# A change to a kernel

A Trainium2 kernel in Tile for eight cores. Each change is traced through the code before it is run; then its result is given, and at the end why.

## The inputs

From the reference program:

~~~python
kernel_name = 'mk_xattn_seq_d2_seqx_r8_cdd753'
~~~

The reference program's inputs, by name, type and shape, before any split over the cores:

~~~text
x: bfloat16 [8, 128, 256]
ctx_2048: bfloat16 [8, 128, 256]
L0_xattn_ln1_w: bfloat16 [256]
L0_xattn_ln1_b: bfloat16 [256]
L0_xattn_ln2_w: bfloat16 [256]
L0_xattn_ln2_b: bfloat16 [256]
L0_xattn_maa_x: bfloat16 [256]
L0_xattn_maa_w1: bfloat16 [256, 160]
L0_xattn_maa_w2: bfloat16 [5, 32, 256]
L0_xattn_maa_stack: bfloat16 [5, 256]
L0_xattn_time_decay: bfloat16 [256]
L0_xattn_decay_w1: bfloat16 [256, 64]
L0_xattn_decay_w2: bfloat16 [64, 256]
L0_xattn_faaaa: bfloat16 [32, 8]
L0_xattn_Wr: bfloat16 [256, 256]
L0_xattn_Wk: bfloat16 [256, 256]
L0_xattn_Wv: bfloat16 [256, 256]
L0_xattn_Wg: bfloat16 [256, 256]
L0_xattn_Wo: bfloat16 [256, 256]
L0_xattn_gn_w: bfloat16 [256]
L0_xattn_gn_b: bfloat16 [256]
L0_xattn_ffn_maa_k: bfloat16 [256]
L0_xattn_ffn_maa_r: bfloat16 [256]
L0_xattn_ffn_Wk: bfloat16 [256, 256]
L0_xattn_ffn_Wr: bfloat16 [256, 256]
L0_xattn_ffn_Wv: bfloat16 [256, 256]
L1_xattn_Wqkv0: bfloat16 [3072, 128]
L1_xattn_Wqkv1: bfloat16 [3072, 128]
L1_xattn_Winj0: bfloat16 [3072, 128]
L1_xattn_Winj1: bfloat16 [3072, 128]
L1_xattn_Wo: bfloat16 [128, 1024]
L1_xattn_bo: bfloat16 [128]
L1_xattn_r_w_bias: bfloat16 [16, 64]
~~~

## The kernel

This version passes the check below.

~~~python
from concourse import mybir
import concourse.bass as bass
from concourse.masks import make_identity
AF = mybir.ActivationFunctionType
ALU = mybir.AluOpType
AX = mybir.AxisListType
BF = mybir.dt.bfloat16
FH = mybir.dt.float16
F32 = mybir.dt.float32
ET = mybir.EngineType
def input_shard_spec():
    c = ("core_a", "core_b", "hbm")
    return {"x": (c, None, None), "ctx_2048": (c, None, None)}
def kernel(tc, ins, outs):
    with tc.sbuf_pool(name="sb", bufs=1) as sb, tc.psum_pool(name="ps", bufs=1) as ps:
        with tc.manual_schedule(engines={ET.PE, ET.Activation, ET.DVE, ET.Pool, ET.SP}):
            _body(tc, ins, outs, sb, ps)
def _body(tc, ins, outs, sb, ps):
    nc = tc.nc
    ins = {k: v[tuple(slice(None) for _ in v.shape)] for k, v in ins.items()}
    P0 = "L0_xattn_"
    P1 = "L1_xattn_"
    V, A, G, PE, SP = nc.vector, nc.scalar, nc.gpsimd, nc.tensor, nc.sync
    def T(shape, dt, name):
        return sb.tile(shape, dt, name=name)
    def bank(i, name, shape=None, dt=F32):
        shape = shape or (128, 512)
        return ps.tile(list(shape), dt, name=name, tag=f"b{i}")
    def mm(o, l, r, start=False, stop=False):
        PE.matmul(o, l, r, start=start, stop=stop, skip_group_check=True)
    def mms(lst, start=True, stop=True):
        n = len(lst)
        for i, (o, l, r) in enumerate(lst):
            mm(o, l, r, start and i == 0, stop and i == n - 1)
    def v2(ap):
        return ap.rearrange("p (a t) -> p a t", a=2)
    xin = ins["x"][0]
    ctx = ins["ctx_2048"][0]
    def load_vec(eng, name, src, n, dt=BF):
        t = T([128, n], dt, name)
        with nc.allow_non_contiguous_dma(reason="small vector"):
            eng.dma_start(out=t[:], in_=src.rearrange("(a p) -> p a", p=128))
        return t
    def load_T(name, src):
        r, c = src.shape
        t = T([128, c // 128, r], BF, name)
        SP.dma_start_transpose(t[:], src)
        return t
    dmy = T([128, 512], BF, "dmy")
    V.memset(dmy[:], 0.0)
    def fill(t, n, cols=512):
        for _ in range(n):
            mm(t[:, 0:cols], dmy[:, 0:128], dmy[:, 0:cols], True, True)
    A.preload_act_table(AF.Abs_reciprocal_sqrt)
    idf = T([128, 128], F32, "idf")
    make_identity(nc, idf[:])
    x = T([128, 256], BF, "x")
    SP.dma_start(out=x[:], in_=xin)
    mw1 = T([128, 2, 160], BF, "mw1")
    A.dma_start(out=mw1[:], in_=ins[P0 + "maa_w1"].rearrange("(a p) c -> p a c", p=128))
    ln1w = load_vec(SP, "ln1w", ins[P0 + "ln1_w"], 2)
    ln1b = load_vec(A, "ln1b", ins[P0 + "ln1_b"], 2)
    mxf = load_vec(G, "mxf", ins[P0 + "maa_x"], 2, F32)
    prev = T([128, 2, 2], BF, "prev")
    with nc.allow_non_contiguous_dma(reason="small vector"):
        G.dma_start(out=prev[:], in_=ctx[0:2].rearrange("r (a p) -> p r a", p=128))
    w2f = T([128, 256], BF, "w2f")
    G.dma_start(out=w2f[:], in_=ins[P0 + "maa_w2"][0:4].flatten_outer_dims())
    eps = T([128, 1], F32, "eps")
    V.memset(eps[:], 1e-5)
    xB = T([128, 128], FH, "xB")
    V.memset(xB[:], 0.0)
    V.memset(xB[32:33, :], 1.0)
    hsel = T([128, 16], BF, "hsel")
    with nc.allow_low_precision(reason="exact 0/1"):
        V.tensor_reduce(hsel[:], idf[:].rearrange("p (h d) -> p h d", d=8), AX.X, ALU.add)
    blk = T([128, 128], BF, "blk")
    V.tensor_copy(blk[:].rearrange("p (h d) -> p h d", d=8), hsel[:, :, None].to_broadcast([128, 16, 8]))
    idb = T([128, 128], BF, "idb")
    V.tensor_copy(idb[:], idf[:])
    Cm = T([128, 128], BF, "Cm")
    ob = T([128, 128], BF, "ob")
    idh = T([128, 128], FH, "idh")
    V.tensor_copy(idh[:], idf[:])
    w2B = T([128, 5, 256], BF, "w2B")
    V.memset(w2B[:], 0.0)
    msk = T([128, 4], F32, "msk")
    V.tensor_reduce(msk[:], idf[:].rearrange("p (f c) -> p f c", f=4), AX.X, ALU.add)
    R = T([128, 1032], BF, "R")
    A.activation(R[:, 0:1024].rearrange("p (d m) -> p d m", d=8), blk[:, None, :].to_broadcast([128, 8, 128]), AF.Copy, scale=-0.125)
    sel = T([128, 8, 128], BF, "sel")
    A.activation(sel[:].rearrange("p d (h k) -> p d h k", k=8),
                 idb[:].rearrange("p (h d) -> p d h", d=8)[:, :, :, None].to_broadcast([128, 8, 16, 8]), AF.Copy)
    dw1 = T([128, 2, 128], BF, "dw1")
    dw2 = T([128, 256], BF, "dw2")
    Cx = T([128, 2, 257], BF, "Cx")
    V.memset(ob[:], 0.0078125)
    wext = [T([128, 4, 128], F32, f"wext{i}") for i in range(2)]
    for i in range(2):
        V.memset(wext[i][:, :, 0:1], 0.0)
    WvT = load_T("WvT", ins[P0 + "Wv"])
    WkT = load_T("WkT", ins[P0 + "Wk"])
    WrT = load_T("WrT", ins[P0 + "Wr"])
    WgT = load_T("WgT", ins[P0 + "Wg"])
    G.dma_start(out=w2B[0:32, 4, :], in_=ins[P0 + "maa_w2"][4])
    G.dma_start(out=w2B[32:33, :, :], in_=ins[P0 + "maa_stack"].rearrange("(o f) e -> o f e", o=1))
    with nc.allow_non_contiguous_dma(reason="small rows"):
        G.dma_start(out=dw1[:, :, 0:64], in_=ins[P0 + "decay_w1"].rearrange("(a p) c -> p a c", p=128))
    G.dma_start(out=dw2[0:64, :], in_=ins[P0 + "decay_w2"])
    tdec = load_vec(G, "tdec", ins[P0 + "time_decay"], 2)
    s0 = T([128, 2, 8], BF, "s0")
    with nc.allow_non_contiguous_dma(reason="state"):
        G.dma_start(out=s0[:], in_=ctx[2:10, :].flatten().rearrange("(T p d) -> p T d", p=128, d=8))
    uvec = load_vec(G, "uvec", ins[P0 + "faaaa"].flatten(), 2, F32)
    W1o = T([128, 1024], BF, "W1o")
    G.dma_start(out=W1o[:], in_=ins[P1 + "Wo"])
    ln2w = load_vec(G, "ln2w", ins[P0 + "ln2_w"], 2)
    ln2b = load_vec(G, "ln2b", ins[P0 + "ln2_b"], 2)
    gnw = load_vec(G, "gnw", ins[P0 + "gn_w"], 2, F32)
    gnb = load_vec(G, "gnb", ins[P0 + "gn_b"], 2, F32)
    u = T([128, 256], BF, "u")
    G.dma_start(out=u[:], in_=ctx)
    fmk = load_vec(G, "fmk", ins[P0 + "ffn_maa_k"], 2)
    def load_n(name, src):
        t = T([128, 2, 256], BF, name)
        SP.dma_start(out=t[:], in_=src.rearrange("(c p) e -> p c e", p=128))
        return t
    Won = load_n("Won", ins[P0 + "Wo"])
    Frn = load_n("Frn", ins[P0 + "ffn_Wr"])
    Fvn = load_n("Fvn", ins[P0 + "ffn_Wv"])
    FkT = load_T("FkT", ins[P0 + "ffn_Wk"])
    Wi = [load_T(f"Wi{c}", ins[P1 + f"Winj{c}"]) for c in range(2)]
    Wq = [load_T("Wq0", ins[P1 + "Wqkv0"]), T([128, 1, 3072], BF, "Wq1")]
    for lo, hi in ((0, 2048), (2048, 3072)):
        SP.dma_start_transpose(Wq[1][:, :, lo:hi], ins[P1 + "Wqkv1"][lo:hi])
    pt = bank(0, "pt")
    fill(pt, 8)
    st = T([128, 6], F32, "st")
    mv = T([128, 2], F32, "mv")
    rs = T([128, 1], F32, "rs")
    V.tensor_scalar(R[:].rearrange("p (d r) -> p d r", r=129)[:, :, 0:128].rearrange("p d (h e) -> p d h e", e=8)[:, :, :, 0],
                    hsel[:, None, :].to_broadcast([128, 8, 16]), 0.875, None, ALU.mult)
    V.bn_stats(st[:], x[:])
    V.bn_aggr(mv[:], st[:])
    A.activation(rs[:], mv[:, 1:2], AF.Abs_reciprocal_sqrt, bias=eps[:])
    bc = T([128, 128], BF, "bc")
    V.scalar_tensor_tensor(bc[:], blk[:], -0.125, idb[:], ALU.mult, ALU.add)
    xh = T([128, 256], FH, "xh")
    V.tensor_scalar(xh[:], x[:], mv[:, 0:1], rs[:], ALU.subtract, ALU.mult)
    V.memset(dw1[:, :, 64:128], 0.0)
    V.memset(dw2[64:128, :], 0.0)
    xe = T([128, 2, 130], FH, "xe")
    V.tensor_copy(xe[:, :, 1], prev[:, 1, :])
    mB = T([128, 2, 160], FH, "mB")
    A.preload_act_table(AF.Exp)
    for e in range(2):
        A.activation(mB[:, e, :], mw1[:, e, :], AF.Copy, scale=mxf[:, e:e + 1])
    nm = T([128, 1], F32, "nm")
    A.activation(nm[:], mv[:, 0:1], AF.Copy, scale=-1.0)
    xc = T([128, 256], FH, "xc")
    A.activation(xc[:], x[:], AF.Identity, bias=nm[:])
    mms([(pt[:, e * 128:(e + 1) * 128], xh[:, e * 128:(e + 1) * 128], idh[:]) for e in range(2)])
    for e in range(2):
        V.tensor_scalar(xe[:, e, 2:130], pt[:, e * 128:(e + 1) * 128], ln1w[:, e:e + 1], ln1b[:, e:e + 1], ALU.mult, ALU.add)
    cur = [xe[:, e, 2:130] for e in range(2)]
    sx = T([128, 2, 128], FH, "sx")
    V.tensor_tensor(sx[:], xe[:, :, 1:129], xe[:, :, 2:130], ALU.subtract)
    pl = bank(1, "pl")
    fill(pl, 3, 256)
    ln = [(pl[0:(128, 32)[o], o * 128:(o + 1) * 128], w_[:, e, o * 128:min(160, o * 128 + 128)], s_[e])
          for w_, s_ in ((mw1, cur), (mB, [sx[:, 0, :], sx[:, 1, :]])) for o in range(2) for e in range(2)]
    mms(ln)
    xA = T([128, 128], FH, "xA")
    A.activation(xA[:], pl[:, 0:128], AF.Tanh)
    A.activation(xB[0:32, :], pl[0:32, 128:256], AF.Tanh)
    w2A = T([128, 4, 256], BF, "w2A")
    for f in (1, 2, 0, 3):
        V.tensor_scalar(w2A[:, f, :], w2f[:], msk[:, f:f + 1], None, ALU.mult)
    V.tensor_scalar(Cm[:], idf[:], -0.0078125, None, ALU.add)
    V.memset(Cx[:].rearrange("p a b -> p (a b)")[:, 128:385], -0.001953125)
    V.memset(Cx[:, :, 256:257], 0.001953125)
    for c in range(2):
        V.tensor_scalar(Cx[:, c, c * 128:(c + 1) * 128], idf[:], 0.5, -0.001953125, ALU.mult, ALU.add)
    pw = bank(0, "pw")
    mms([(pw[:, 0:128], dw1[:, e, :], cur[e]) for e in range(2)], stop=False)
    def feat(pf, WT, src, start, stop):
        mms([(pf[:, o * 128:(o + 1) * 128], WT[:, e, o * 128:(o + 1) * 128], src[e]) for o in range(2) for e in range(2)], start, stop)
    xm = {}
    def pm_mm(f, b):
        pm = bank(b, f"pm{f}")
        l = []
        for e in range(2):
            o = pm[:, e * 128:(e + 1) * 128]
            if f < 4:
                l.append((o, w2A[:, f, e * 128:(e + 1) * 128], xA[:]))
            l.append((o, w2B[:, f, e * 128:(e + 1) * 128], xB[:]))
        mms(l)
        return pm
    def xm_tt(f, pm):
        t = T([128, 2, 128], FH, f"xm{f}")
        V.tensor_tensor(t[:], v2(pm[:, 0:256]), sx[:], ALU.mult)
        xm[f] = [t[:, e, :] for e in range(2)]
    pvT = bank(5, "pvT")
    feat(pvT, WvT, cur, True, False)
    pm1 = pm_mm(1, 2)
    pm2 = pm_mm(2, 3)
    pm0 = pm_mm(0, 4)
    pkT = bank(6, "pkT")
    feat(pkT, WkT, cur, True, False)
    xm_tt(1, pm1)
    xm_tt(2, pm2)
    xm_tt(0, pm0)
    mms([(pw[:, 0:128], dw1[:, e, :], xm[1][e]) for e in range(2)], start=False)
    dwT = T([128, 128], FH, "dwT")
    A.activation(dwT[:], pw[:, 0:128], AF.Tanh)
    pm3 = pm_mm(3, 2)
    xm_tt(3, pm3)
    ae = [T([128, 8, 128], BF, f"ae{i}") for i in range(2)]
    for i in range(2):
        V.tensor_copy(ae[i][:, :, 0], s0[:, i, :])
    feat(pvT, WvT, xm[2], False, True)
    vT = T([128, 2, 128], FH, "vT")
    A.copy(vT[:], v2(pvT[:, 0:256]))
    blkU = T([128, 2, 128], BF, "blkU")
    for i in range(2):
        A.activation(blkU[:, i, :], blk[:], AF.Copy, scale=uvec[:, i:i + 1])
    pm4 = pm_mm(4, 4)
    xm_tt(4, pm4)
    feat(pkT, WkT, xm[0], False, True)
    kT = T([128, 2, 128], FH, "kT")
    V.tensor_copy(kT[:], v2(pkT[:, 0:256]))
    pw2 = bank(1, "pw2")
    mms([(pw2[:, i * 128:(i + 1) * 128], dw2[:, i * 128:(i + 1) * 128], dwT[:]) for i in range(2)])
    e1 = T([128, 2, 128], F32, "e1")
    A.activation(e1[:, 0, :], pw2[:, 0:128], AF.Exp, bias=tdec[:, 0:1])
    def vexp(c, b):
        Ti, dh = c // 2, c % 2
        pv = bank(b, f"pv{c}")
        mms([(pv[:, d * 128:(d + 1) * 128], sel[:, dh * 4 + d, :], vT[:, Ti, :]) for d in range(4)])
        return pv
    pv0 = vexp(0, 0)
    A.activation(wext[0][:, :, 1:128], e1[:, 0:1, 0:127].to_broadcast([128, 4, 127]), AF.Exp, scale=-1.0)
    pv1 = vexp(1, 3)
    prT = bank(7, "prT")
    feat(prT, WrT, cur, True, False)
    feat(prT, WrT, xm[3], False, True)
    V.tensor_tensor(ae[0][:, 0:4, 1:128], pv0[:].rearrange("p (d t) -> p d t", d=4)[:, :, 0:127],
                    kT[:, 0:1, 0:127].to_broadcast([128, 4, 127]), ALU.mult)
    ve = {}
    def ve_copy(c, pv):
        ve[c] = T([128, 4, 128], BF, f"ve{c}")
        A.copy(ve[c][:], pv[:].rearrange("p (d t) -> p d t", d=4))
    def ae_tt(eng, c):
        Ti, dh = c // 2, c % 2
        eng.tensor_tensor(ae[Ti][:, dh * 4:dh * 4 + 4, 1:128], ve[c][:, :, 0:127],
                          kT[:, Ti:Ti + 1, 0:127].to_broadcast([128, 4, 127]), ALU.mult)
    ve_copy(1, pv1)
    pv2 = vexp(2, 5)
    pv3 = vexp(3, 0)
    rT = T([128, 2, 128], BF, "rT")
    A.copy(rT[:], v2(prT[:, 0:256]))
    ve_copy(2, pv2)
    A.activation(e1[:, 1, :], pw2[:, 128:256], AF.Exp, bias=tdec[:, 1:2])
    A.activation(wext[1][:, :, 1:128], e1[:, 1:2, 0:127].to_broadcast([128, 4, 127]), AF.Exp, scale=-1.0)
    S = {}
    pr = {}
    def scan(c):
        Ti, dh = c // 2, c % 2
        S[c] = T([128, 4, 128], BF, f"S{c}")
        V.tensor_tensor_scan(S[c][:].rearrange("p a b -> p (a b)"), wext[Ti][:].rearrange("p a b -> p (a b)"),
                             ae[Ti][:, dh * 4:dh * 4 + 4, :].rearrange("p a b -> p (a b)"), 0.0, ALU.mult, ALU.add)
    def prod(c):
        pr[c] = T([128, 4, 128], BF, f"pr{c}")
        V.tensor_tensor(pr[c][:], S[c][:], rT[:, c // 2:c // 2 + 1, :].to_broadcast([128, 4, 128]), ALU.mult)
    patt = [bank(6 + i, f"patt{i}") for i in range(2)]
    def red(c):
        Ti, dh = c // 2, c % 2
        for d in range(4):
            o = (dh * 4 + d) * 128
            mm(patt[Ti][:, 0:128], R[:, o:o + 128], pr[c][:, d, :], start=(dh == 0 and d == 0), stop=(c == 3 and d == 3))
    ae_tt(G, 1)
    ae_tt(G, 2)
    scan(0)
    prod(0)
    pg = bank(2, "pg")
    feat(pg, WgT, cur, True, False)
    feat(pg, WgT, xm[4], False, True)
    ve_copy(3, pv3)
    rk = T([128, 2, 128], BF, "rk")
    G.tensor_tensor(rk[:], rT[:], kT[:], ALU.mult)
    ae_tt(G, 3)
    th = T([128, 256], F32, "th")
    A.activation(th[:], pg[:, 0:256], AF.Tanh, scale=0.5)
    A.preload_act_table(AF.Abs_reciprocal_sqrt)
    scan(1)
    scan(2)
    prod(1)
    prod(2)
    pn = [bank((1, 5)[i], f"pn{i}") for i in range(2)]
    pwo = [bank((0, 3)[e], f"pwo{e}") for e in range(2)]
    pFr = bank(4, "pFr")
    for e in range(2):
        mms([(pwo[e][:, 0:257], Won[:, c, e * 128:(e + 1) * 128], Cx[:, c, :]) for c in range(2)])
    def wT(pt_, Wn):
        mms([(pt_[:, (e * 2 + c) * 128:(e * 2 + c + 1) * 128], Wn[:, c, e * 128:(e + 1) * 128], idb[:]) for c in range(2) for e in range(2)])
    red(0)
    wT(pFr, Frn)
    pc = bank(5, "pc")
    mms([(pc[:, i * 128:(i + 1) * 128], blkU[:, i, :], rk[:, i, :]) for i in range(2)])
    cx = T([128, 2, 128], FH, "cx")
    A.copy(cx[:], v2(pc[:, 0:256]))
    cv = T([128, 2, 128], BF, "cv")
    G.tensor_tensor(cv[:], cx[:], vT[:], ALU.mult)
    fmr = load_vec(G, "fmr", ins[P0 + "ffn_maa_r"], 2)
    fk1 = T([128, 2, 256], BF, "fk1")
    G.tensor_tensor(fk1[:], FkT[:], fmk[:, :, None].to_broadcast([128, 2, 256]), ALU.mult)
    rwf = load_vec(G, "rwf", ins[P1 + "r_w_bias"].flatten(), 8, F32)
    bof = load_vec(G, "bof", ins[P1 + "bo"], 1, F32)
    xe2 = T([128, 2, 130], FH, "xe2")
    G.tensor_tensor(xe2[:, :, 1], prev[:, 0, :], ln2b[:], ALU.subtract)
    FrT = T([128, 2, 256], BF, "FrT")
    A.copy(FrT[:].rearrange("p a b -> p (a b)"), pFr[:])
    fr1 = T([128, 2, 256], BF, "fr1")
    G.tensor_tensor(fr1[:], FrT[:], fmr[:, :, None].to_broadcast([128, 2, 256]), ALU.mult)
    fill(pn[0], 2)
    red(1)
    red(2)
    fill(pn[0], 2)
    mm(patt[0][:, 0:128], bc[:], cv[:, 0, :], stop=True)
    mm(patt[1][:, 0:128], bc[:], cv[:, 1, :])
    WoW = [T([128, 2, 257], FH, f"WoW{i}") for i in range(2)]
    def wow(i, e):
        A.activation(WoW[i][:, e, :], pwo[e][:, 0:257], AF.Copy, scale=(gnw, gnb)[i][:, e:e + 1])
    sq = T([128, 2, 128], BF, "sq")
    rg = T([128, 2, 128], F32, "rg")
    pgn = T([128, 2, 128], F32, "pgn")
    agT = T([128, 2, 128], FH, "agT")
    g2T = T([128, 2, 128], FH, "g2T")
    def gn_var(i):
        A.activation(sq[:, i, :], patt[i][:, 0:128], AF.Square)
        mm(pn[i][:, 0:128], blk[:], sq[:, i, :], True, True)
        A.activation(rg[:, i, :], pn[i][:, 0:128], AF.Abs_reciprocal_sqrt, bias=eps[:], scale=0.125)
    def out_proj(i, e, t, stop=False):
        for o in range(2):
            mm(pxc[:, o * 128:(o + 1) * 128], WoW[i][:, e, o * 128:(o + 1) * 128], t)
        mm(px1[:, 0:256], t, WoW[i][:, e, 0:256])
        mm(px1[:, 0:256], t, WoW[i][:, e, 256:257].to_broadcast([128, 256]), stop=stop)
    def gn_out(i):
        V.tensor_tensor(agT[:, i, :], pgn[:, i, :], rg[:, i, :], ALU.mult)
        out_proj(0, i, agT[:, i, :], i == 1)
    scan(3)
    prod(3)
    wow(1, 0)
    wow(1, 1)
    gn_var(0)
    wow(0, 0)
    wow(0, 1)
    fill(pn[1], 1)
    red(3)
    px1 = bank(1, "px1")
    pxc = bank(4, "pxc")
    mms([(pxc[:, o * 128:(o + 1) * 128], xc[:, o * 128:(o + 1) * 128], idh[:]) for o in range(2)], stop=False)
    V.scalar_tensor_tensor(g2T[:].rearrange("p a b -> p (a b)"), th[:], 1.0, pg[:, 0:256], ALU.add, ALU.mult)
    V.tensor_tensor(pgn[:, 0, :], patt[0][:, 0:128], g2T[:, 0, :], ALU.mult)
    gn_var(1)
    mm(px1[:, 0:256], idb[:], x[:], start=True)
    WoC = T([128, 8, 128], FH, "WoC")
    pwc = [bank(6 + i, f"pwc{i}") for i in range(2)]
    def woc(i):
        for n in range(4):
            o = (i * 4 + n) * 128
            mm(pwc[i][:, n * 128:(n + 1) * 128], W1o[:, o:o + 128], Cm[:], n == 0, n == 3)
    for e in range(2):
        out_proj(1, e, g2T[:, e, :])
    gn_out(0)
    V.tensor_tensor(pgn[:, 1, :], patt[1][:, 0:128], g2T[:, 1, :], ALU.mult)
    woc(0)
    pFv = bank(0, "pFv")
    wT(pFv, Fvn)
    FvT = T([128, 2, 256], BF, "FvT")
    A.copy(FvT[:].rearrange("p a b -> p (a b)"), pFv[:])
    gn_out(1)
    V.tensor_copy(WoC[:, 0:4, :], pwc[0][:].rearrange("p (n o) -> p n o", n=4))
    woc(1)
    V.tensor_copy(WoC[:, 4:8, :], pwc[1][:].rearrange("p (n o) -> p n o", n=4))
    mxs = []
    for p in range(2):
        m = T([128, 2, 128], BF, f"mx{p}")
        G.memset(m[:], 0.0)
        mxs.append(m)
    v1 = T([128, 2, 16, 65], FH, "v1")
    G.memset(v1[:, :, :, 64:65], 1.0)
    hot = T([128, 128], BF, "hot")
    G.memset(hot[:], 0.0)
    G.memset(hot[0:1, :], 1.0)
    G.memset(hot[64:65, :], 1.0)
    def uc(c):
        return u[:, c * 128:(c + 1) * 128]
    pj = {}
    def qk_u(p, b=6):
        pj[p] = bank(b, f"pq{p}")
        l = []
        for w in range(2):
            o0 = w * 1024 + p * 128
            l += [(pj[p][:, w * 256 + c * 128:w * 256 + (c + 1) * 128], Wi[c][:, 0, o0:o0 + 128], uc(c)) for c in range(2)]
        mms(l, stop=False)
    sqx = T([128, 2, 128], BF, "sqx")
    rs2 = T([128, 128], F32, "rs2")
    A.activation(sqx[:], v2(pxc[:, 0:256]), AF.Square)
    pk = bank(3, "pk")
    prr = bank(5, "prr")
    mms([(pk[:, o * 128:(o + 1) * 128], FkT[:, e, o * 128:(o + 1) * 128], ln2b[:, e:e + 1].to_broadcast([128, 128])) for e in range(2) for o in range(2)], stop=False)
    mms([(prr[:, 0:256], ln2b[:, e:e + 1].to_broadcast([128, 128]), FrT[:, e, :]) for e in range(2)], stop=False)
    pvar = bank(2, "pvar")
    fill(pvar, 1)
    mms([(pvar[:, 0:128], ob[:], sqx[:, e, :]) for e in range(2)])
    A.activation(rs2[:], pvar[:, 0:128], AF.Abs_reciprocal_sqrt, bias=eps[:], scale=0.5)
    A.preload_act_table(AF.Exp)
    for e in range(2):
        V.scalar_tensor_tensor(xe2[:, e, 2:130], pxc[:, e * 128:(e + 1) * 128], ln2w[:, e:e + 1], rs2[:], ALU.mult, ALU.mult)
    cur2 = [xe2[:, e, 2:130] for e in range(2)]
    sx2 = T([128, 2, 128], FH, "sx2")
    V.tensor_tensor(sx2[:], xe2[:, :, 1:129], xe2[:, :, 2:130], ALU.subtract)
    fill(pvar, 2)
    mms([(pk[:, o * 128:(o + 1) * 128], FkT[:, e, o * 128:(o + 1) * 128], cur2[e]) for e in range(2) for o in range(2)], False, False)
    mms([(prr[:, 0:256], cur2[e], FrT[:, e, :]) for e in range(2)], False, False)
    mms([(pk[:, o * 128:(o + 1) * 128], fk1[:, e, o * 128:(o + 1) * 128], sx2[:, e, :]) for e in range(2) for o in range(2)], False, True)
    mms([(prr[:, 0:256], sx2[:, e, :], fr1[:, e, :]) for e in range(2)], False, True)
    kk = T([128, 2, 128], FH, "kk")
    r1 = T([128, 2, 128], FH, "r1")
    V.tensor_scalar(r1[:], v2(pk[:, 0:256]), 0.0, None, ALU.max)
    V.tensor_tensor(kk[:], r1[:], r1[:], ALU.mult)
    thr = T([128, 256], F32, "thr")
    A.activation(thr[:], prr[:, 0:256], AF.Tanh, scale=0.5)
    pq0 = [bank(6, "pq0"), bank(7, "pk0")]
    for w in range(2):
        mms([(pq0[w][:, c * 128:(c + 1) * 128], Wi[c][:, 0, w * 1024:w * 1024 + 128], uc(c)) for c in range(2)], stop=False)
    qk_u(1, 2)
    pkv = bank(4, "pkv")
    mms([(pkv[:, 0:256], kk[:, e, :], FvT[:, e, :]) for e in range(2)])
    pvv = {}
    def v_u(hf, c, b):
        pvv[hf, c] = bank(b, f"pvv{hf}{c}")
        o0 = 2048 + hf * 512
        mm(pvv[hf, c][:], uc(c), Wi[c][:, 0, o0:o0 + 512], start=True)
    v_u(0, 0, 3)
    v_u(0, 1, 5)
    tmp = T([128, 256], F32, "tmp")
    V.scalar_tensor_tensor(tmp[:], thr[:], 1.0, pkv[:, 0:256], ALU.add, ALU.mult)
    z = T([128, 256], FH, "z")
    V.scalar_tensor_tensor(z[:], tmp[:], 0.5, px1[:, 0:256], ALU.mult, ALU.add)
    zb = T([128, 256], FH, "zb")
    G.tensor_scalar(zb[:], z[:], bof[:], None, ALU.add)
    every = T([128, 8, 256], BF, "every")
    mine = T([128, 256], BF, "mine")
    def zc(c):
        return z[:, c * 128:(c + 1) * 128]
    qT, kT1 = {}, {}
    attn = T([128, 8, 2, 128], FH, "attn")
    attT = T([128, 8, 256], FH, "attT")
    def qk_z(p):
        l = []
        for w in range(2):
            o0 = w * 1024 + p * 128
            l += [(pj[p][:, w * 256 + c * 128:w * 256 + (c + 1) * 128], Wq[c][:, 0, o0:o0 + 128], zc(c)) for c in range(2)]
        mms(l, start=False)
    def q_evac(p):
        qT[p] = T([128, 256], FH, f"q{p}")
        A.activation(qT[p][:], pj[p][:, 0:256], AF.Identity, bias=rwf[:, p:p + 1])
    def k_evac(p):
        kT1[p] = T([128, 256], FH, f"k{p}")
        V.tensor_scalar(kT1[p][:], pj[p][:, 256:512], 0.125, None, ALU.mult)
    def v_z(hf, c):
        o0 = 2048 + hf * 512
        mm(pvv[hf, c][:], zc(c), Wq[c][:, 0, o0:o0 + 512], stop=True)
    def v_evac(hf, c):
        A.copy(v1[:, c, hf * 8:(hf + 1) * 8, 0:64], pvv[hf, c][:].rearrange("p (h d) -> p h d", d=64))
    s1b, s2b, po, mT, Pt, pmx, ptt = {}, {}, {}, {}, {}, {}, {}
    def s1(p):
        s1b[p] = [bank((4, 7)[par] if p == 1 else par, f"s1_{p}_{par}") for par in range(2)]
        for it in range(2):
            for par in range(2):
                r0 = par * 64
                mm(s1b[p][par][:, it * 256:(it + 1) * 256], qT[p][r0:r0 + 64, it * 128:(it + 1) * 128], kT1[p][r0:r0 + 64, :], it == 0, it == 1)
    def maxes(p):
        with nc.allow_low_precision(reason="max rounded to bf16"):
            for par in range(2):
                V.tensor_reduce(mxs[p % 2][:, :, 64 * par], s1b[p][par][:].rearrange("p (i j) -> p i j", i=2), AX.X, ALU.max, negate=True)
    def tm(p):
        pmx[p] = bank(2, f"pmx{p}", (128, 2, 128), BF)
        for it in range(2):
            PE.transpose(pmx[p][:, it, :], mxs[p % 2][:, it, :], idb[:])
    def tm_evac(eng, p):
        mT[p] = T([128, 2, 128], BF, f"mT{p}")
        (A.copy if eng is A else V.tensor_copy)(mT[p][:], pmx[p][:])
    def s2_main(p):
        s2b[p] = [bank(par if p == 7 else (3, 5)[par], f"s2_{p}_{par}") for par in range(2)]
        for jt in range(2):
            for par in range(2):
                r0 = par * 64
                mm(s2b[p][par][:, jt * 256:(jt + 1) * 256], kT1[p][r0:r0 + 64, jt * 128:(jt + 1) * 128], qT[p][r0:r0 + 64, :], jt == 0)
    def s2_shift(p):
        for par in range(2):
            r0 = par * 64
            mm(v2(s2b[p][par][:]), hot[r0:r0 + 64, :],
               mT[p][r0:r0 + 64].rearrange("p a b -> p (a b)")[:, None, :].to_broadcast([64, 2, 256]), stop=True)
    def s2(p):
        s2_main(p)
        s2_shift(p)
    def exps(p):
        for par in range(2):
            Pt[2 * p + par] = T([128, 2, 256], BF, f"P{2 * p + par}")
            A.activation(Pt[2 * p + par][:], v2(s2b[p][par][:]), AF.Exp)
    def pv(p):
        po[p] = bank(2 if p == 6 else 4, f"po{p}")
        n = 0
        for par in range(2):
            h = 2 * p + par
            for it in range(2):
                o = (it * 2 + par) * 65
                for jt in range(2):
                    mm(po[p][:, o:o + 65], Pt[h][:, jt, it * 128:(it + 1) * 128], v1[:, jt, h, :], n == 0, n == 7)
                    n += 1
    def norm(p):
        ov = po[p][:, 0:260].rearrange("p (g d) -> p g d", d=65)
        rc = T([128, 4], F32, f"rc{p}")
        V.reciprocal(rc[:], ov[:, :, 64])
        V.tensor_tensor(attn[:, p].rearrange("p i (h d) -> p (i h) d", d=64), ov[:, :, 0:64], rc[:, :, None].to_broadcast([128, 4, 64]), ALU.mult)
    def pv_half(p, par):
        t = po[p, par] = bank((3, 5)[par], f"po{p}_{par}")
        for it in range(2):
            for jt in range(2):
                mm(t[:, it * 65:it * 65 + 65], Pt[2 * p + par][:, jt, it * 128:(it + 1) * 128], v1[:, jt, 2 * p + par, :], it + jt == 0, it + jt == 2)
    def norm_half(p, par):
        ov = po[p, par][:, 0:130].rearrange("p (g d) -> p g d", d=65)
        rc = T([128, 2], F32, f"rc{p}_{par}")
        V.reciprocal(rc[:], ov[:, :, 64])
        V.tensor_tensor(attn[:, p, :, par * 64:par * 64 + 64], ov[:, :, 0:64], rc[:, :, None].to_broadcast([128, 2, 64]), ALU.mult)
    def ptr(p):
        ptt[p] = bank({5: 4, 7: 0}.get(p, 7), f"ptr{p}", (128, 2, 128), FH)
        for it in range(2):
            PE.transpose(ptt[p][:, it, :], attn[:, p, it, :], idh[:])
    def ptr_evac(p):
        (V.tensor_copy if p >= 4 else A.copy)(v2(attT[:, p, :]), ptt[p][:])
    def collective_ctx():
        return tc.collective(replica_groups=[list(range(8))], shared_outs=[every[:]], sems=4)
    with collective_ctx() as cc:
        recv = cc.sems
        for w in range(2):
            mms([(pq0[w][:, c * 128:(c + 1) * 128], Wq[c][:, 0, w * 1024:w * 1024 + 128], zc(c)) for c in range(2)], start=False)
        qk_z(1)
        qT[0] = T([128, 256], FH, "q0")
        A.activation(qT[0][:], pq0[0][:, 0:256], AF.Identity, bias=rwf[:, 0:1])
        kT1[0] = T([128, 256], FH, "k0")
        V.tensor_scalar(kT1[0][:], pq0[1][:, 0:256], 0.125, None, ALU.mult)
        def py_mm(n):
            mm(py[:, 0:256], WoC[:, n, :], attT[:, n, :], stop=(n == 7))
        q_evac(1)
        k_evac(1)
        v_z(0, 0)
        s1(0)
        maxes(0)
        v_evac(0, 0)
        qk_u(2)
        qk_z(2)
        k_evac(2)
        q_evac(2)
        s1(1)
        v_z(0, 1)
        v_evac(0, 1)
        maxes(1)
        tm(0)
        tm_evac(A, 0)
        v_u(1, 0, 3)
        v_z(1, 0)
        v_evac(1, 0)
        qk_u(3)
        qk_z(3)
        k_evac(3)
        q_evac(3)
        s1(2)
        maxes(2)
        v_u(1, 1, 4)
        v_z(1, 1)
        for s in range(1, 7):
            if 4 <= s + 2 < 8:
                q_evac(s + 2)
            if s >= 4:
                ptr_evac(s - 4)
            s2(s - 1)
            tm(s)
            exps(s - 1)
            tm_evac(A, s)
            if s == 1:
                v_evac(1, 1)
            if s + 3 < 8:
                qk_u(s + 3)
                qk_z(s + 3)
                k_evac(s + 3)
            if s >= 3:
                ptr(s - 3)
            if s >= 2:
                pv(s - 2)
                norm(s - 2)
            if s == 6:
                py = bank(6, "py")
                mm(py[:, 0:256], Cm[:], zb[:], start=True)
                for n in range(3):
                    py_mm(n)
            if s + 2 < 8:
                s1(s + 2)
                maxes(s + 2)
        ptr_evac(3)
        s2_main(6)
        tm(7)
        tm_evac(A, 7)
        s2_shift(6)
        pv(5)
        norm(5)
        s2(7)
        exps(6)
        exps(7)
        A.preload_act_table(AF.Abs_reciprocal_sqrt)
        ptr(4)
        ptr_evac(4)
        py_mm(3)
        ptr(5)
        ptr_evac(5)
        pv(6)
        norm(6)
        pv_half(7, 0)
        py_mm(4)
        py_mm(5)
        norm_half(7, 0)
        ptr(6)
        pv_half(7, 1)
        norm_half(7, 1)
        ptr_evac(6)
        pvr = bank(2, "pvr")
        fill(pvr, 1)
        ptr(7)
        ptr_evac(7)
        py_mm(6)
        fill(pvr, 1)
        py_mm(7)
        fill(pvr, 1)
        sq3 = T([128, 256], BF, "sq3")
        A.activation(sq3[:], py[:, 0:256], AF.Square)
        mm(pvr[:, 0:256], ob[:], sq3[:], True, True)
        rs3 = T([128, 256], F32, "rs3")
        A.activation(rs3[:], pvr[:, 0:256], AF.Abs_reciprocal_sqrt, bias=eps[:])
        V.tensor_tensor(mine[:], py[:, 0:256], rs3[:], ALU.mult)
        for h in range(4):
            r = slice(h * 32, h * 32 + 32)
            cc.remote_dma_broadcast_einops(every[r], mine[r], remote_sem=recv[h], repeat="R p f -> S p R f")
        for h in range(4):
            cc.wait_inc(recv[h], 16, acquire=[every[h * 32:h * 32 + 32]])
    for h in range(4):
        r = slice(h * 32, h * 32 + 32)
        SP.dma_start(out=outs[0][:, r, :].rearrange("b p l -> p b l"), in_=every[r])
~~~

## The check

Each version is built for the chip and then run in the instruction-level simulator with its race detector on. The run must end, and the outputs must be finite and agree with the reference within bounds. A version can fail by a data race, a semaphore race, a deadlock, NaN or inf, wrong values, a read of memory that it has not written, or a refusal by the build. The simulator fills memory that was never written with NaN and refuses most reads of bytes that still belong to an earlier tile. Tile gives a tile its slot at its first write; tiles of one tag take their slots in the order in which the code first writes them, while other ready work may be reordered; a deadlock over slots is found when the kernel is built.

## Change 1, to the kernel above

~~~diff
--- before.py
+++ after.py
@@ -63,7 +63,7 @@
     mxf = load_vec(G, "mxf", ins[P0 + "maa_x"], 2, F32)
     prev = T([128, 2, 2], BF, "prev")
     with nc.allow_non_contiguous_dma(reason="small vector"):
-        G.dma_start(out=prev[:], in_=ctx[0:2].rearrange("r (a p) -> p r a", p=128))
+        SP.dma_start(out=prev[:], in_=ctx[0:2].rearrange("r (a p) -> p r a", p=128))
     w2f = T([128, 256], BF, "w2f")
     G.dma_start(out=w2f[:], in_=ins[P0 + "maa_w2"][0:4].flatten_outer_dims())
     eps = T([128, 1], F32, "eps")
@@ -121,6 +121,7 @@
     u = T([128, 256], BF, "u")
     G.dma_start(out=u[:], in_=ctx)
     fmk = load_vec(G, "fmk", ins[P0 + "ffn_maa_k"], 2)
+    fmr = load_vec(G, "fmr", ins[P0 + "ffn_maa_r"], 2)
     def load_n(name, src):
         t = T([128, 2, 256], BF, name)
         SP.dma_start(out=t[:], in_=src.rearrange("(c p) e -> p c e", p=128))
@@ -298,34 +299,26 @@
     prod(2)
     pn = [bank((1, 5)[i], f"pn{i}") for i in range(2)]
     pwo = [bank((0, 3)[e], f"pwo{e}") for e in range(2)]
-    pFr = bank(4, "pFr")
     for e in range(2):
         mms([(pwo[e][:, 0:257], Won[:, c, e * 128:(e + 1) * 128], Cx[:, c, :]) for c in range(2)])
     def wT(pt_, Wn):
         mms([(pt_[:, (e * 2 + c) * 128:(e * 2 + c + 1) * 128], Wn[:, c, e * 128:(e + 1) * 128], idb[:]) for c in range(2) for e in range(2)])
     red(0)
-    wT(pFr, Frn)
     pc = bank(5, "pc")
     mms([(pc[:, i * 128:(i + 1) * 128], blkU[:, i, :], rk[:, i, :]) for i in range(2)])
     cx = T([128, 2, 128], FH, "cx")
     A.copy(cx[:], v2(pc[:, 0:256]))
     cv = T([128, 2, 128], BF, "cv")
     G.tensor_tensor(cv[:], cx[:], vT[:], ALU.mult)
-    fmr = load_vec(G, "fmr", ins[P0 + "ffn_maa_r"], 2)
     fk1 = T([128, 2, 256], BF, "fk1")
     G.tensor_tensor(fk1[:], FkT[:], fmk[:, :, None].to_broadcast([128, 2, 256]), ALU.mult)
+    xe2 = T([128, 2, 130], FH, "xe2")
+    G.tensor_tensor(xe2[:, :, 1], prev[:, 0, :], ln2b[:], ALU.subtract)
     rwf = load_vec(G, "rwf", ins[P1 + "r_w_bias"].flatten(), 8, F32)
     bof = load_vec(G, "bof", ins[P1 + "bo"], 1, F32)
-    xe2 = T([128, 2, 130], FH, "xe2")
-    G.tensor_tensor(xe2[:, :, 1], prev[:, 0, :], ln2b[:], ALU.subtract)
-    FrT = T([128, 2, 256], BF, "FrT")
-    A.copy(FrT[:].rearrange("p a b -> p (a b)"), pFr[:])
-    fr1 = T([128, 2, 256], BF, "fr1")
-    G.tensor_tensor(fr1[:], FrT[:], fmr[:, :, None].to_broadcast([128, 2, 256]), ALU.mult)
     fill(pn[0], 2)
     red(1)
     red(2)
-    fill(pn[0], 2)
     mm(patt[0][:, 0:128], bc[:], cv[:, 0, :], stop=True)
     mm(patt[1][:, 0:128], bc[:], cv[:, 1, :])
     WoW = [T([128, 2, 257], FH, f"WoW{i}") for i in range(2)]
@@ -336,51 +329,54 @@
     pgn = T([128, 2, 128], F32, "pgn")
     agT = T([128, 2, 128], FH, "agT")
     g2T = T([128, 2, 128], FH, "g2T")
-    def gn_var(i):
-        A.activation(sq[:, i, :], patt[i][:, 0:128], AF.Square)
-        mm(pn[i][:, 0:128], blk[:], sq[:, i, :], True, True)
-        A.activation(rg[:, i, :], pn[i][:, 0:128], AF.Abs_reciprocal_sqrt, bias=eps[:], scale=0.125)
     def out_proj(i, e, t, stop=False):
         for o in range(2):
             mm(pxc[:, o * 128:(o + 1) * 128], WoW[i][:, e, o * 128:(o + 1) * 128], t)
         mm(px1[:, 0:256], t, WoW[i][:, e, 0:256])
         mm(px1[:, 0:256], t, WoW[i][:, e, 256:257].to_broadcast([128, 256]), stop=stop)
-    def gn_out(i):
-        V.tensor_tensor(agT[:, i, :], pgn[:, i, :], rg[:, i, :], ALU.mult)
-        out_proj(0, i, agT[:, i, :], i == 1)
     scan(3)
     prod(3)
     wow(1, 0)
     wow(1, 1)
-    gn_var(0)
+    A.activation(sq[:, 0, :], patt[0][:, 0:128], AF.Square)
     wow(0, 0)
+    mm(pn[0][:, 0:128], blk[:], sq[:, 0, :], True, True)
+    fill(pn[1], 1)
+    A.activation(rg[:, 0, :], pn[0][:, 0:128], AF.Abs_reciprocal_sqrt, bias=eps[:], scale=0.125)
     wow(0, 1)
-    fill(pn[1], 1)
     red(3)
     px1 = bank(1, "px1")
     pxc = bank(4, "pxc")
-    mms([(pxc[:, o * 128:(o + 1) * 128], xc[:, o * 128:(o + 1) * 128], idh[:]) for o in range(2)], stop=False)
     V.scalar_tensor_tensor(g2T[:].rearrange("p a b -> p (a b)"), th[:], 1.0, pg[:, 0:256], ALU.add, ALU.mult)
     V.tensor_tensor(pgn[:, 0, :], patt[0][:, 0:128], g2T[:, 0, :], ALU.mult)
-    gn_var(1)
+    A.activation(sq[:, 1, :], patt[1][:, 0:128], AF.Square)
+    mms([(pxc[:, o * 128:(o + 1) * 128], xc[:, o * 128:(o + 1) * 128], idh[:]) for o in range(2)], stop=False)
     mm(px1[:, 0:256], idb[:], x[:], start=True)
+    mm(pn[1][:, 0:128], blk[:], sq[:, 1, :], True, True)
+    A.activation(rg[:, 1, :], pn[1][:, 0:128], AF.Abs_reciprocal_sqrt, bias=eps[:], scale=0.125)
+    out_proj(1, 0, g2T[:, 0, :])
+    V.tensor_tensor(agT[:, 0, :], pgn[:, 0, :], rg[:, 0, :], ALU.mult)
+    V.tensor_tensor(pgn[:, 1, :], patt[1][:, 0:128], g2T[:, 1, :], ALU.mult)
+    out_proj(1, 1, g2T[:, 1, :])
+    pFr = bank(0, "pFr")
+    wT(pFr, Frn)
+    out_proj(0, 0, agT[:, 0, :])
+    V.tensor_tensor(agT[:, 1, :], pgn[:, 1, :], rg[:, 1, :], ALU.mult)
+    FrT = T([128, 2, 256], BF, "FrT")
+    A.copy(FrT[:].rearrange("p a b -> p (a b)"), pFr[:])
+    fr1 = T([128, 2, 256], BF, "fr1")
+    G.tensor_tensor(fr1[:], FrT[:], fmr[:, :, None].to_broadcast([128, 2, 256]), ALU.mult)
     WoC = T([128, 8, 128], FH, "WoC")
     pwc = [bank(6 + i, f"pwc{i}") for i in range(2)]
     def woc(i):
         for n in range(4):
             o = (i * 4 + n) * 128
             mm(pwc[i][:, n * 128:(n + 1) * 128], W1o[:, o:o + 128], Cm[:], n == 0, n == 3)
-    for e in range(2):
-        out_proj(1, e, g2T[:, e, :])
-    gn_out(0)
-    V.tensor_tensor(pgn[:, 1, :], patt[1][:, 0:128], g2T[:, 1, :], ALU.mult)
     woc(0)
-    pFv = bank(0, "pFv")
-    wT(pFv, Fvn)
+    V.tensor_copy(WoC[:, 0:4, :], pwc[0][:].rearrange("p (n o) -> p n o", n=4))
+    out_proj(0, 1, agT[:, 1, :], True)
+    pFv = bank(3, "pFv")
     FvT = T([128, 2, 256], BF, "FvT")
-    A.copy(FvT[:].rearrange("p a b -> p (a b)"), pFv[:])
-    gn_out(1)
-    V.tensor_copy(WoC[:, 0:4, :], pwc[0][:].rearrange("p (n o) -> p n o", n=4))
     woc(1)
     V.tensor_copy(WoC[:, 4:8, :], pwc[1][:].rearrange("p (n o) -> p n o", n=4))
     mxs = []
@@ -407,14 +403,15 @@
     sqx = T([128, 2, 128], BF, "sqx")
     rs2 = T([128, 128], F32, "rs2")
     A.activation(sqx[:], v2(pxc[:, 0:256]), AF.Square)
-    pk = bank(3, "pk")
+    pk = bank(0, "pk")
     prr = bank(5, "prr")
     mms([(pk[:, o * 128:(o + 1) * 128], FkT[:, e, o * 128:(o + 1) * 128], ln2b[:, e:e + 1].to_broadcast([128, 128])) for e in range(2) for o in range(2)], stop=False)
     mms([(prr[:, 0:256], ln2b[:, e:e + 1].to_broadcast([128, 128]), FrT[:, e, :]) for e in range(2)], stop=False)
     pvar = bank(2, "pvar")
-    fill(pvar, 1)
     mms([(pvar[:, 0:128], ob[:], sqx[:, e, :]) for e in range(2)])
     A.activation(rs2[:], pvar[:, 0:128], AF.Abs_reciprocal_sqrt, bias=eps[:], scale=0.5)
+    wT(pFv, Fvn)
+    A.copy(FvT[:].rearrange("p a b -> p (a b)"), pFv[:])
     A.preload_act_table(AF.Exp)
     for e in range(2):
         V.scalar_tensor_tensor(xe2[:, e, 2:130], pxc[:, e * 128:(e + 1) * 128], ln2w[:, e:e + 1], rs2[:], ALU.mult, ALU.mult)
~~~

### Trace

1. Hunks in order.
 - `prev` load moves from `G` to `SP`; 512 two-byte elements.
 - `fmr` load moves up to follow `fmk` on `G`.
 - The early `pFr` (b4), `FrT` and `fr1` work is removed; `xe2[:, :, 1]` moves before the `rwf` load; one `fill(pn[0], 2)` goes.
 - `gn_var` and `gn_out` are inlined and interleaved; `pFr` moves to b0 and its evacuation lands here; `pFv` moves from b0 to b3 with its matmuls deferred; the first `WoC` copy moves up.
 - `pk` moves from b3 to b0; `fill(pvar, 1)` goes; `wT(pFv, Fvn)` and the `FvT` copy land after `rs2`.

2. `prev` on SP. Does the queue change lose a feature? The Trainium skill's DMA page ties casting and accumulation to GpSimd, and a plain copy may be issued from SP. `x` goes through SP into a BF tile, and the 2-byte transposes read the weights, so those inputs are bf16; `ctx` is printed only with G loads, into BF tiles. Many plainly uncast BF tiles (`ln2w`, `ln2b`, `fmk`) also load on G beside `ln1w` on SP, so the G queue alone is no sign of a cast. A float32 `ctx` would make this DMA illegal; no printed line shows one. The shape is harmless: per partition, r steps 256 and a steps 128 with count 2, so the four source elements form one step-128 run. Readers are `V.tensor_copy(xe[:, :, 1], prev[:, 1, :])` and the `xe2` subtract, both after the load in code order, and Tile derives the DMA wait. A residue of doubt on dtype remains.

3. `fmr` early. The name is bound before its only reader, `fr1`. The load depends on nothing. `xe2` allocation and its column write stand before `xe2[:, e, 2:130]` and the `sx2` read of columns 1:129. Column 1 is written by G, columns 2..129 by V; the read covers exactly 1..129. Closed.

4. b4 chain. Formerly pm0, pm4, pFr, pxc, pkv; now pm0, pm4, pxc, pkv. The last reader of pm4 is `xm_tt(4, pm4)`, far earlier on V. `pxc` is therefore free at its first matmul.

5. b0 chain: pv3, pwo0, pFr, pk, s1_0_0. The last reader of pwo0 is `wow(0, 0)` on Activation, issued before `rg[:, 0, :]`. `wT(pFr, Frn)` comes later in the code. Could PE wait there on an Activation instruction that itself needs later PE work? `wow(0, 0)` needs only pwo0 and `gnw`. No cycle. pFr's reader is the `FrT` copy; it follows `rg[:, 1, :]` on Activation, which needs `mm(pn[1]...)`, issued earlier on PE. `pk`'s first matmul waits for that copy. `pk` is read by `r1` on V, before `s1(0)` writes `s1_0_0`.

6. b3 chain: pv1, pwo1, pFv, pvv00. `bank(3, "pFv")` is called early, but the slot is given at `wT(pFv, Fvn)`. The last reader of pwo1, `wow(0, 1)`, is long issued. `FvT` is copied before `v_u(0, 0, 3)`, and `FvT` is written before `pkv` reads it. `pk` no longer stands in b3, so no third claimant sits between.

7. b1 and b5. b1: pw2, pn0, px1. `fill(pn[0], 2)` remains once and is followed by `mm(pn[0]..., True, True)` and the `rg[:, 0, :]` read; then px1's first write is `mm(px1[:, 0:256], idb[:], x[:], start=True)`. That write waits for `rg` 0, whose inputs are already issued on PE. b5: pc is first written before `fill(pn[1], 1)`, though pn1's tile call is earlier; pc's reader, the `cx` copy, comes first on Activation. `prr` takes b5 after `rg` 1. All orders agree.

8. b6 and b7: patt0, patt1, pwc0, pwc1. Readers of patt0 are `sq` 0 and `pgn` 0; readers of patt1 are `sq` 1 and `pgn` 1. All four stand before `woc(0)`. PE at `woc(0)` waits on `pgn` 0 on V, which needs `g2T` only. `woc(1)` waits on `pgn` 1. On V the order is g2T, pgn0, agT0, pgn1, agT1, WoC copy 0, WoC copy 1. agT1 waits `rg` 1, whose `mm(pn[1]...)` precedes on PE; copy 0 waits `woc(0)`, preceding `out_proj(0, 1)` which needs agT1, earlier on V. No loop closes.

9. Accumulation groups. Could a start clear another's bits? The PSUM page says a `first_mm` clears a whole bank over the written quadrants. `pxc`: the first matmul of `mms(..., stop=False)` has start, the second half finds clear bits, then out_proj (1,0), (1,1), (0,0), (0,1) add. `px1` starts before the same four calls. `pn` sits in b5 at that time, `pFr` in b0, pwc in b6, so interleaved starts hit other banks. Each out_proj occurs exactly once with the operands of the old loop; float32 sums merely change order. `wT` starts on the first of four column blocks in an empty bank and covers 512 columns, so the copies of whole `pFr` and `pFv` read written bytes.

10. Operands. `agT` 0 reads rg0 and pgn0, agT1 reads rg1 and pgn1; each is written earlier in code. `WoW[0][:, 0]` and `WoW[0][:, 1]` are both written before `out_proj(0, 0)`. GpSimd's `fr1` reads FrT, fmr, all SBUF, so the no-PSUM rule holds. The moved G order (`fr1` before the `mxs` memsets) makes G wait on the FrT copy, and nothing earlier on PE or Activation needs those memsets.

11. Same-bank engine pairs: Activation reads patt1 for `sq` 1 while V reads it for `pgn` 1. The PSUM page makes even read against read a collision; Tile serialises same-bank pairs within a tensor, so this is held apart.

12. `pvar`. Does removing `fill(pvar, 1)` expose unwritten columns? `rs2` reads 0:128, which the `ob` matmuls write with start on the first. The later `fill(pvar, 2)` follows `rs2` in code and waits for it. Table use also holds: `FvT` is a Copy, after `rs2` and before `A.preload_act_table(AF.Exp)`; copy sits in every set.

13. Weighing. All PSUM tag chains keep reader before successor, no wait loop forms, and values only reassociate. The riskiest new access is `pFr` in b0, closed by `wow(0, 0)` standing before `wT(pFr, Frn)` and the `FrT` copy standing before `pk`. The remaining doubt is the dtype of `ctx` on SP. The forecast is a pass.

Verdict before the run: it passes the check (chance of passing: 88 in 100).

### Result

The version passed the check.

## Why change 1 passed

A near version deadlocked:

~~~text
concourse.bass_interp.DeadlockException: Deadlock detected!
Tile pxc_483 (needed by I-487, InstMatmult from kernel.py::30) is waiting for a slot of tag 'b4' of pool 'ps' (bufs=1); all of that tag's slots are held by pFr_419.
If the tiles on a line above must be live at the same time, raise bufs= for their tag or give some of them another tag.
Core 0, ins I-488, InstMatmult from kernel.py::30 deadlocked waiting for instruction I-487, InstMatmult from kernel.py::30 to start in instruction I-488
Core 0, ins I-489, InstMatmult from kernel.py::30 deadlocked waiting for instruction I-488, InstMatmult from kernel.py::30 to start in instruction I-489
[cut]
~~~

From that version to this one:

~~~diff
--- before.py
+++ after.py
@@ -300,5 +300,4 @@
     pn = [bank((1, 5)[i], f"pn{i}") for i in range(2)]
     pwo = [bank((0, 3)[e], f"pwo{e}") for e in range(2)]
-    pFr = bank(4, "pFr")
     for e in range(2):
         mms([(pwo[e][:, 0:257], Won[:, c, e * 128:(e + 1) * 128], Cx[:, c, :]) for c in range(2)])
@@ -306,5 +305,4 @@
         mms([(pt_[:, (e * 2 + c) * 128:(e * 2 + c + 1) * 128], Wn[:, c, e * 128:(e + 1) * 128], idb[:]) for c in range(2) for e in range(2)])
     red(0)
-    wT(pFr, Frn)
     pc = bank(5, "pc")
     mms([(pc[:, i * 128:(i + 1) * 128], blkU[:, i, :], rk[:, i, :]) for i in range(2)])
@@ -361,4 +359,6 @@
     V.tensor_tensor(pgn[:, 1, :], patt[1][:, 0:128], g2T[:, 1, :], ALU.mult)
     out_proj(1, 1, g2T[:, 1, :])
+    pFr = bank(0, "pFr")
+    wT(pFr, Frn)
     out_proj(0, 0, agT[:, 0, :])
     V.tensor_tensor(agT[:, 1, :], pgn[:, 1, :], rg[:, 1, :], ALU.mult)
@@ -376,5 +376,5 @@
     V.tensor_copy(WoC[:, 0:4, :], pwc[0][:].rearrange("p (n o) -> p n o", n=4))
     out_proj(0, 1, agT[:, 1, :], True)
-    pFv = bank(0, "pFv")
+    pFv = bank(3, "pFv")
     FvT = T([128, 2, 256], BF, "FvT")
     woc(1)
@@ -404,5 +404,5 @@
     rs2 = T([128, 128], F32, "rs2")
     A.activation(sqx[:], v2(pxc[:, 0:256]), AF.Square)
-    pk = bank(3, "pk")
+    pk = bank(0, "pk")
     prr = bank(5, "prr")
     mms([(pk[:, o * 128:(o + 1) * 128], FkT[:, e, o * 128:(o + 1) * 128], ln2b[:, e:e + 1].to_broadcast([128, 128])) for e in range(2) for o in range(2)], stop=False)
~~~

The easy place to break is the single slot of tag `b4`. The tool message reports `pxc_483`, needed by I-487, waiting for that slot while `pFr_419` holds it. The near version wrote `pFr` early, through `pFr = bank(4, "pFr")` and `wT(pFr, Frn)` after `red(0)`. Its reader `A.copy(FrT[:]..., pFr[:])` is no changed line, so there too it stands after the `pxc` matmuls.

From the code, the loop likely closes so. `mms([(pxc[:, ...` waits on PE for the slot, and `mm(pn[1][:, 0:128], blk[:], sq[:, 1, :], True, True)` stands behind it. `A.activation(rg[:, 1, :], ...)` needs that product. The `FrT` copy that would release `pFr` stands behind `rg` on Activation. The cut message prints only its first links.

This version gives `pFr` the slot of `b0`, with `wT(pFr, Frn)` after `out_proj(1, 1, ...)`. The last reader there, `wow(0, 0)`, has been issued, and `b4` passes from `pm4` to `pxc` with nothing between. The `FrT` copy then stands before `pk` takes `b0`. In the passing kernel `pFr` also held `b4`, but there the `FrT` copy preceded the `pxc` matmuls. The rule is from code and message: with `bufs=1`, a tile's last reader must not depend on the next tile's first write.

The trace in hindsight. The forecast was right. Steps 4 and 5 decided it: step 4 saw that `pFr` leaves `b4`, and step 5 tested whether PE could wait on an Activation instruction that needs later PE work. That is the loop the near version met.

Two remarks are false, without effect on the verdict. Step 9 says the float32 sums change order, and step 13 that values reassociate. In both versions `pxc` and `px1` take the x term first and then `out_proj` (1, 0), (1, 1), (0, 0), (0, 1), so the order of their sums is unchanged. Step 8 also says that `pgn` 0 needs `g2T` only, but it reads `patt[0]` too, whose matmuls PE issues before `woc(0)`.

Step 2 left the dtype of `ctx` open and inferred it from the other loads, though the input list prints `ctx_2048` as bfloat16; the pass settles that the build and the simulator accept `SP.dma_start(out=prev[:], ...)`. Step 11 rested on Tile serialising same-bank pairs, and the run reported no race. Neither point is settled for the chip, where this version was not run.

To carry over. When a tile of a single-slot tag moves to another bank, or its evacuation moves later, check that its last reader can run without waiting on anything queued behind the first write of that tag's next tile.
